# A change to a kernel

A Trainium2 kernel in raw Bass. Each change is traced through the code before it is run; then its result is given, and at the end why.

## The inputs

From the reference program:

~~~python
kernel_name = 'mk_xattn_ffn_d1_seqx_r4_2f1d88'
~~~

The reference program's inputs, by name, type and shape:

~~~text
x: float32 [32, 128, 256]
ctx_1024: float32 [32, 128, 256]
L0_xattn_w_proj: float32 [256, 256]
L0_xattn_b_proj: float32 [256]
L0_ffn_Wr: float32 [8, 256]
L0_ffn_br: float32 [8]
L0_ffn_W1: float32 [8, 1024, 256]
L0_ffn_b1: float32 [8, 1024]
L0_ffn_W2: float32 [8, 256, 1024]
L0_ffn_b2: float32 [8, 256]
~~~

## The kernel

This version passes the check below. Parts that the changes do not touch are left out, as marked.

~~~python
from contextlib import ExitStack
import concourse.bass as bass
from concourse import mybir
P = 128
D = 256
H = 16
DH = D // H
PAIRS = H // 2
NB = 32
TOK = NB * P
E = 8
F = 1024
KC = D // P
FC = F // P
TILES = TOK // P + E - 1
REGION = TOK + P
SPARE = E * REGION
ROW = D + 16
NOWHERE = 1.0e6
SCALE = 1.0 / DH ** 0.5
EPS = 1e-5
F32 = mybir.dt.float32
# ... lines 23 to 26 left out
ALU = mybir.AluOpType
ACT = mybir.ActivationFunctionType
AX = mybir.AxisListType
CONST_COLS = {}
CONST_WIDTH = 0
# ... lines 32 to 36 left out
RING = (("p2", 1), ("p3", 1), ("p0", 0), ("p1", 0), ("q_a", -1), ("q_b", -1), ("n", 3), ("o", 1))
UNROLL = 4
FIRST_A, LAST_A = -5, NB + 4
LOOP_A = (2, 7)
FIRST_F, LAST_F = -3, TILES + 1
LOOP_F = (1, 9)
def uses_before(step):
    return sum(1 for s in range(FIRST_A, step) for _, lag in RING if 0 <= s - lag < NB)
STEADY = uses_before(UNROLL * LOOP_A[0]) - len(RING) * UNROLL * LOOP_A[0]
class Step:
    def __init__(self, round_, place, count):
        self.round, self.place, self.count = round_, place, count
        self.fixed = isinstance(round_, int)
        self.number = UNROLL * round_ + place
    def has(self, lag, least=0):
        return not self.fixed or least <= self.number - lag < self.count
    def item(self, lag):
        return self.number - lag
    def side(self, lag, n=2):
        return (self.place - lag) % n
    def turn(self, lag, n=2):
        return UNROLL // n * self.round + (self.place - lag) // n
    def ring(self, name, back=0):
        at = [n for n, _ in RING].index(name)
        if not self.fixed:
            return self.number * len(RING) + (STEADY - back * len(RING) + at)
        s = self.number - back
        return uses_before(s) + sum(1 for _, lag in RING[:at] if 0 <= s - lag < NB)
    def bank(self, name):
        if self.fixed:
            return self.ring(name) % 2
        return (STEADY + [n for n, _ in RING].index(name)) % 2
def walk(engine, first, last, loop, count, body):
    for s in range(first, UNROLL * loop[0]):
        body(Step(s // UNROLL, s % UNROLL, count))
    with engine.Fori(loop[0], loop[1]) as round_:
        for place in range(UNROLL):
            body(Step(round_, place, count))
    for s in range(UNROLL * loop[1], last + 1):
        body(Step(s // UNROLL, s % UNROLL, count))
def spread(ap, axis, n):
    names = [f"a{i}" for i in range(len(ap.shape))]
    inner = names[:axis] + [f"(o {names[axis]})"] + names[axis + 1:]
    out = names[:axis] + ["o", names[axis]] + names[axis + 1:]
    v = ap.rearrange(" ".join(inner) + " -> " + " ".join(out), o=1)
    shape = list(v.shape)
    shape[axis] = n
    return v.to_broadcast(shape)
def repeat_last(ap, n):
    names = [f"a{i}" for i in range(len(ap.shape))]
    v = ap.rearrange(" ".join(names[:-1] + [f"({names[-1]} o)"]) + " -> " + " ".join(names + ["o"]), o=1)
    return v.to_broadcast(list(ap.shape) + [n])
def build(nc, x, ctx_rows, ctx_heads, w_proj_t, b_proj, wr_t, b_r, experts, b1_cols, b2, consts, out):
    routed = nc.dram_tensor("routed", (SPARE + P, ROW), F32).ap()
    x_rows = x.rearrange("b t d -> (b t) d")
    out_rows = out.rearrange("b t d -> (b t) d")
    with ExitStack() as ctx:
        def sb(name, shape, dt, where=None):
            return (where or ctx).enter_context(nc.sbuf_tensor(name, shape, dt))
        def sem(name):
            return ctx.enter_context(nc.semaphore(name))
        def sems(name):
            return [sem(f"{name}{i}") for i in range(2)]
        psum_s = [ctx.enter_context(nc.psum_tensor(f"scores{h}", [P, PAIRS, P], F32)) for h in range(2)]
        psum_r = [ctx.enter_context(nc.psum_tensor(f"transfer{i}", [P, 512], F32)) for i in range(2)]
        psum_m = [ctx.enter_context(nc.psum_tensor(f"sums{i}", [P, 512], F32)) for i in range(2)]
        cst = sb("cst", [P, CONST_WIDTH], F32)
        def const(name):
            a, b = CONST_COLS[name]
            return cst[:, a:b]
        ident = const("ident")
        before = sb("before", [P, P], BF16)
        ones_bf = sb("ones_bf", [P, P], BF16)
        b_proj_parts = sb("b_proj_parts", [P, D], BF16)
        w_proj_sb = sb("w_proj_sb", [P, KC, D], F32)
        wr_sb = sb("wr_sb", [P, KC, E], F32)
        b1_sb = sb("b1_sb", [P, E, FC], F32)
        w_sb = sb("w_sb", [P, 4 * E, F], F32)
        taken = sb("taken", [P, E], BF16)
# ... lines 116 to 122 left out
        stats1, root1, shift1, norm1 = sem("stats1"), sem("root1"), sem("shift1"), sem("norm1")
        q_lo = sem("q_lo")
        k_neg, k_split, k_ready = sem("k_neg"), sem("k_split"), sem("k_ready")
        scores_done = sems("scores_done")
        row_max = sem("row_max")
        shifted_done = sems("shifted_done")
        ring_full, ring_read = sem("ring_full"), sem("ring_read")
        pv_done, pv_read, back_done = sem("pv_done"), sem("pv_read"), sem("back_done")
        recip_done, o_done = sem("recip_done"), sem("o_done")
        proj_done, x2_done = sem("proj_done"), sem("x2_done")
        stats2, root2, shift2, norm2 = sem("stats2"), sem("root2"), sem("shift2"), sem("norm2")
        logits_done, logits_read = sem("logits_done"), sem("logits_read")
        choice, hot_done = sem("choice"), sem("hot_done")
        rank_done, taken_done, place, place_done = sem("rank_done"), sem("taken_done"), sem("place"), sem("place_done")
        number_set = sem("number_set")
        CHAIN = 3
        CONSTS_IN = 16 * 6
        CONSTS_SET = 7
        NUMBERS = 9
        SMALL = 384
        QUAD = 4
        a = ExitStack()
        with a:
# ... lines 146 to 163 left out
            x2n_t = sb("x2n_t", [P, KC, P], F32, a)
# ... lines 165 to 170 left out
            recip = sb("recip", [P, H], F32, a)
            logits = sb("logits", [P, E], F32, a)
            top = sb("top", [P, E], F32, a)
            top_at = sb("top_at", [P, E], U32, a)
            top_f = sb("top_f", [P, 1], F32, a)
# ... lines 176 to 183 left out
                def step(s):
                    if s.has(-1, 1):
                        sp.wait_ge(scores_done[1], s.item(-1))
                    elif s.has(-1):
                        sp.wait_ge(consts_set, CONSTS_SET)
                    elif s.has(0):
                        sp.wait_ge(pv_done, s.item(0) - 1)
                    if s.has(0):
                        p = s.side(0)
                        sp.dma_start(v_one[p][:, :, :].rearrange("p h e -> p (h e)"), ctx_rows[bass.ds(s.item(0) * P, P), :]).then_inc(v_in[p], 16)
                    if s.has(-1):
                        p = s.side(-1)
                        sp.wait_ge(k_split, s.item(-1) + 1)
                        for h in range(2):
                            sp.dma_start(k_t[64 * h:64 * h + 64, :, h, :].bitcast(F32), k_parts[p][64 * h:64 * h + 64, :, :].bitcast(F32)).then_inc(k_ready, 16)
                    if s.has(-5):
                        p = s.side(-5, 4)
                        if s.has(-5, 4):
                            sp.wait_ge(norm1, s.item(-5) - 3)
                        sp.dma_start(x_sb[p][:, :], x_rows[bass.ds(s.item(-5) * P, P), :]).then_inc(x_in[p], 16)
                    if s.has(1):
                        p = s.side(1)
                        if s.has(1, 2):
                            sp.wait_ge(x2_done, s.item(1) - 1)
                        sp.dma_start(xr_sb[p][:, :], x_rows[bass.ds(s.item(1) * P, P), :]).then_inc(xr_in[p], 16)
                    if s.has(-4):
                        p = s.side(-4)
                        if s.has(-4, 2):
                            sp.wait_ge(k_split, s.item(-4) - 1)
                        for h in range(2):
                            sp.dma_start(k_raw[p][64 * h:64 * h + 64, :, :],
                                         spread(ctx_heads[bass.ds(s.item(-4), 1), h].rearrange("b d j s -> (b d) (j s)"), 0, 4)
                                         ).then_inc(k_in[p], 16)
                    if s.has(0):
                        sp.dma_start(w_sb[:, bass.ds(s.item(0), 1), :].rearrange("p c f -> p (c f)"),
                                     experts[bass.ds(s.item(0), 1)].rearrange("c p f -> (c p) f")).then_inc(experts_in, 16)
                walk(sp, FIRST_A, LAST_A, (LOOP_A[0], LOOP_A[1] - 1), NB, step)
            @block.gpsimd
            def _(pool):
                pool.memset(pad[:, :], 0.0).then_inc(number_set, 1)
                for p in range(4):
                    pool.memset(row[p][:, D:ROW], 0.0).then_inc(number_set, 1)
                pool.wait_ge(consts_in, CONSTS_IN)
                pool.wait_ge(number_set, 5)
                pool.memset(pad[:, D:D + 1], NOWHERE).then_inc(consts_set, 1)
                for p in range(4):
                    pool.tensor_scalar(row[p][:, D:D + 1], const("lane"), float((p - UNROLL) * P), None, ALU.add).then_inc(number_set, 1)
                def step(s):
                    if s.has(3):
                        p = s.side(3)
                        pool.wait_ge(stats2, CHAIN * (s.item(3) + 1))
                        if s.has(3, 2):
                            pool.wait_ge(norm2, s.item(3) - 1)
                        pool.tensor_tensor(rs2[p][:, :], ve2[p][:, :], const("power"), ALU.pow).then_inc(root2, 1)
                    if s.has(-3):
                        q = s.side(-3)
                        pool.wait_ge(stats1, CHAIN * (s.item(-3) + 1))
                        if s.has(-3, 2):
                            pool.wait_ge(norm1, s.item(-3) - 1)
                        pool.tensor_tensor(rs1[q][:, :], ve1[q][:, :], const("power"), ALU.pow).then_inc(root1, 1)
                    if s.has(3):
                        pool.wait_ge(root2, s.item(3) + 1)
                    if s.has(-3):
                        pool.wait_ge(root1, s.item(-3) + 1)
                    if s.has(3):
                        r = s.side(3, 4)
                        if s.has(3, 4):
                            pool.wait_ge(row_out[r], 16 * s.turn(3, 4))
                        else:
                            pool.wait_ge(number_set, 6 + r)
                        pool.tensor_tensor(row[r][:, D:D + 1], row[r][:, D:D + 1], const("round"), ALU.add).then_inc(number_set, 1)
                        pool.tensor_scalar(nm2[p][:, :], mv2[p][:, 0:1], rs2[p][:, 0:1], -1.0, ALU.mult, ALU.mult).then_inc(shift2, 1)
                    if s.has(-3):
                        pool.tensor_scalar(nm1[q][:, :], mv1[q][:, 0:1], rs1[q][:, 0:1], -1.0, ALU.mult, ALU.mult).then_inc(shift1, 1)
                    if s.has(-2):
                        p = s.side(-2)
                        pool.wait_ge(k_neg, s.item(-2) + 1)
                        pool.tensor_tensor(k_parts[p][:, :, :], k_raw[p][:, :, :], k_parts[p][:, :, :].bitcast(F32), ALU.add
                                           ).then_inc(k_split, 1)
                        pool.wait_ge(norm1, s.item(-2) + 1)
                        lo = [q_parts[p][:, :, c, 1, :] for c in range(2)]
                        hi = [q_parts[p][:, :, c, 0, :] for c in range(2)]
                        x_heads = xn[:, :].rearrange("p (h d) -> p h d", h=H)
                        pool.tensor_tensor(lo[0], x_heads, hi[0], ALU.subtract).then_inc(q_lo, 1)
                    if s.has(5):
                        pool.wait_ge(number_set, NUMBERS + s.item(5) + 1)
                        pool.wait_ge(place_done, s.item(5) + 1)
                    if s.has(-2):
                        pool.tensor_tensor(lo[1], x_heads, hi[1], ALU.subtract).then_inc(q_lo, 1)
                    if s.has(5):
                        r = s.side(5, 4)
                        pool.indirect_dma_start(
                            out=routed, out_offset=bass.IndirectOffsetOnAxis(ap=spot_i[r][:, 0:1], axis=0),
                            in_=row[r][:, :], in_offset=None).then_inc(row_out[r], 16)
                walk(pool, FIRST_A, LAST_A, LOOP_A, NB, step)
                for p in range(4):
# ... lines 280 to 282 left out
            def _(act):
                act.dma_start(b_proj_sb[:, :], spread(b_proj, 0, P)).then_inc(consts_in, 16)
                act.dma_start(w_proj_sb[:, :, :], w_proj_t.rearrange("(c p) n -> p c n", p=P)).then_inc(consts_in, 16)
                act.dma_start(wr_sb[:, :, :], wr_t.rearrange("(c p) n -> p c n", p=P)).then_inc(consts_in, 16)
                act.dma_start(b_r_sb[:, :], spread(b_r, 0, P)).then_inc(consts_in, 16)
                act.dma_start(b1_sb[:, :, :], b1_cols).then_inc(consts_in, 16)
                act.wait_ge(consts_set, CONSTS_SET)
                act.dma_start(routed[SPARE:SPARE + P, :], pad[:, :]).then_inc(spare_written, 16)
                def read_ring(s, name, out, func, scale=1.0):
                    n = s.ring(name)
                    act.wait_ge(ring_full, n + 1)
                    src = psum_r[s.bank(name)][:, 0:out.free_size()]
                    if len(out.shape) == 3:
                        src = src.rearrange("p (c t) -> p c t", c=out.shape[1])
                    act.activation(out, src, func, scale=scale).then_inc(ring_read, 1)
                def step(s):
                    if s.has(1):
                        if s.has(1, 1):
                            act.wait_ge(pv_done, s.item(1))
                        for n in range(2, 4):
                            read_ring(s, f"p{n}", p_t[:, 4 * n:4 * n + 4, :], ACT.Exp, scale=SCALE)
                    if s.has(3):
                        p, r = s.side(3), s.side(3, 4)
                        act.wait_ge(shift2, s.item(3) + 1)
                        if s.has(3, 1):
                            act.wait_ge(ring_full, s.ring("n", 1) + 1)
                        act.activation(x2n[:, :], row[r][:, 0:D], ACT.Identity, bias=nm2[p][:, 0:1], scale=rs2[p][:, 0:1]).then_inc(norm2, 1)
                    if s.has(-2):
                        p, r = s.side(-2), s.side(-2, 4)
                        act.wait_ge(shift1, s.item(-2) + 1)
                        if s.has(-2, 2):
                            act.wait_ge(ring_full, s.ring("q_b", 1) + 1)
                        act.activation(q_parts[p][:, :, :, 0, :].bitcast(F32R),
                                       spread(x_sb[r][:, :].rearrange("p (h d) -> p h d", h=H), 2, 2),
                                       ACT.Identity, bias=nm1[p][:, 0:1], scale=rs1[p][:, 0:1])
                        if s.has(-2, 1):
                            act.wait_ge(q_lo, 2 * s.item(-2))
                        act.activation(xn[:, :], x_sb[r][:, :], ACT.Identity, bias=nm1[p][:, 0:1], scale=rs1[p][:, 0:1]).then_inc(norm1, 1)
                    if s.has(1):
                        act.wait_ge(pv_done, s.item(1) + 1)
                        if s.has(1, 1):
                            act.wait_ge(back_done, s.item(1))
                        act.activation(pv_t[:, :, :], psum_m[0][:, :].rearrange("p (g t) -> p g t", t=P), ACT.Copy).then_inc(pv_read, 1)
                    if s.has(0):
                        for n in range(2):
                            read_ring(s, f"p{n}", p_t[:, 4 * n:4 * n + 4, :], ACT.Exp, scale=SCALE)
                    if s.has(-1):
                        if s.has(-1, 1):
                            act.wait_ge(scores_done[1], s.item(-1))
                        for n, name in enumerate(("q_a", "q_b")):
                            read_ring(s, name, q_t[:, 4 * n:4 * n + 4, :], ACT.Copy)
                    if s.has(3):
                        if s.has(3, 1):
                            act.wait_ge(logits_done, s.item(3))
                        read_ring(s, "n", x2n_t[:, :, :], ACT.Copy)
                    if s.has(1):
                        if s.has(1, 1):
                            act.wait_ge(proj_done, s.item(1))
                        read_ring(s, "o", o_t[:, :, :], ACT.Copy)
                    if s.has(-3):
                        p = s.side(-3)
                        act.wait_ge(k_in[p], 32 * (s.turn(-3) + 1))
                        if s.has(-3, 2):
                            act.wait_ge(k_ready, 32 * (s.item(-3) - 1))
                        act.activation(k_parts[p][:, :, :], k_raw[p][:, :, :], ACT.Copy, scale=const("minus_hi")).then_inc(k_neg, 1)
                walk(act, FIRST_A, LAST_A, LOOP_A, NB, step)
            @block.tensor
            def _(pe):
                pe.wait_ge(consts_in, CONSTS_IN)
                pe.wait_ge(consts_set, CONSTS_SET)
                def transposes(s, name, parts):
                    n = s.ring(name)
                    if not s.fixed or n >= 2:
                        pe.wait_ge(ring_read, n - 1)
                    for c, part in enumerate(parts):
                        last = pe.transpose(psum_r[s.bank(name)][:, P * c:P * c + P], part, ident)
                    last.then_inc(ring_full, 1)
                def scores(s, half):
                    if s.has(-1, 1):
                        pe.wait_ge(shifted_done[half], s.item(-1))
                    for j in range(PAIRS // 2):
                        pair = PAIRS // 2 * half + j
                        last = pe.matmul(psum_s[half][:, 2 * j:2 * j + 2, :], q_t[:, pair, :], k_t[:, pair, :, :],
                                         start=True, stop=True)
                    last.then_inc(scores_done[half], 1)
                def step(s):
                    small = psum_m[1][:, SMALL:SMALL + 2 * E]
                    if s.has(1):
                        pe.wait_ge(shifted_done[1], s.item(1) + 1)
                        for n in range(2, 4):
                            transposes(s, f"p{n}", [shifted[1][:, 4 * n - 8 + j, :] for j in range(4)])
                    if s.has(2):
                        pe.wait_ge(o_done, s.item(2) + 1)
                    if s.has(5):
                        b = s.item(5)
                        pe.wait_ge(hot_done, b + 1)
                        if s.has(5, 1):
                            pe.wait_ge(taken_done, b)
                            pe.wait_ge(place, b)
                        pe.matmul(small[:, 0:E], before[:, :], hot[s.side(5)][:, :], start=True, stop=False)
                        pe.matmul(small[:, 0:E], ones_bf[:, :], taken[:, :], start=False, stop=True).then_inc(rank_done, 1)
                    if s.has(4):
                        pe.wait_ge(ring_read, s.ring("n", 1) + 1)
                        if s.has(4, 1):
                            pe.wait_ge(logits_read, s.item(4))
                        for c in range(KC):
                            last = pe.matmul(small[:, E:2 * E], x2n_t[:, c, :], wr_sb[:, c, :], start=(c == 0), stop=(c == KC - 1))
                        last.then_inc(logits_done, 1)
                    if s.has(2):
                        pe.wait_ge(ring_read, s.ring("o", 1) + 1)
                        pe.matmul(psum_m[1][:, 0:D], ones_bf[:, :], b_proj_parts[:, :], start=True, stop=False)
                        for c in range(KC):
                            last = pe.matmul(psum_m[1][:, 0:D], o_t[:, c, :], w_proj_sb[:, c, :], start=False, stop=(c == KC - 1))
                        last.then_inc(proj_done, 1)
                    if s.has(1):
                        b = s.item(1)
                        pe.wait_ge(ring_read, s.ring("p3") + 1)
                        pe.wait_ge(v_in[s.side(1)], 16 * (s.turn(1) + 1))
                        if s.has(1, 1):
                            pe.wait_ge(pv_read, b)
                        for h in range(H):
                            j, g = h % QUAD, h // QUAD
                            last = pe.matmul(psum_m[0][32 * j:32 * j + DH + 1, P * g:P * g + P], v_one[s.side(1)][:, h, :], p_t[:, h, :],
                                             start=True, stop=True)
                        last.then_inc(pv_done, 1)
                    if s.has(0):
                        pe.wait_ge(shifted_done[0], s.item(0) + 1)
                        for n in range(2):
                            transposes(s, f"p{n}", [shifted[0][:, 4 * n + j, :] for j in range(4)])
                    if s.has(1):
                        pe.wait_ge(pv_read, s.item(1) + 1)
                        if s.has(2):
                            pe.wait_ge(x2_done, s.item(2) + 1)
                        if s.has(4):
                            pe.wait_ge(logits_read, s.item(4) + 1)
                        if s.has(5):
                            pe.wait_ge(place, s.item(5) + 1)
                        for g in range(H // QUAD):
                            last = pe.transpose(psum_m[1][:, P * g:P * g + P], pv_t[:, g, :], ident)
                        last.then_inc(back_done, 1)
                    if s.has(-1):
                        pe.wait_ge(q_lo, 2 * (s.item(-1) + 1))
# ... lines 425 to 430 left out
                    if s.has(-1):
                        pe.wait_ge(ring_read, s.ring("q_b") + 1)
                        pe.wait_ge(k_ready, 32 * (s.item(-1) + 1))
                        scores(s, 0)
                    if s.has(1):
                        pe.wait_ge(o_done, s.item(1) + 1)
                        flat = o_sb[:, :, :].rearrange("p h d -> p (h d)")
                        transposes(s, "o", [flat[:, P * c:P * c + P] for c in range(KC)])
                    if s.has(-1):
                        scores(s, 1)
                walk(pe, FIRST_A, LAST_A, LOOP_A, NB, step)
            @block.vector
            def _(dve):
                dve.memset(k_t[:, :, :, :].bitcast(F32), 0.0).then_inc(consts_set, 1)
                dve.memset(psum_m[0][:, :], 0.0).then_inc(consts_set, 1)
                dve.memset(ones_bf[:, :], 1.0).then_inc(consts_set, 1)
                dve.wait_ge(consts_in, CONSTS_IN)
                dve.tensor_copy(before[:, :], const("before")).then_inc(consts_set, 1)
                dve.tensor_copy(taken[:, :], const("taken_first")).then_inc(consts_set, 1)
                split, rest, kept = sem("split"), o_sb[:, :, :].rearrange("p h d -> p (h d)"), xr_sb[1][:, :]
                dve.tensor_copy(b_proj_parts[:, :], b_proj_sb[:, :]).then_inc(split, 1)
# ... lines 452 to 466 left out
                def largest(s, half):
                    b = s.item(0)
                    dve.wait_ge(scores_done[half], b + 1)
                    if s.has(0, 1):
                        dve.wait_ge(shifted_done[half], b)
                    dve.tensor_reduce(smax[:, 8 * half:8 * half + 8], psum_s[half][:, :, :], AX.X, ALU.max).then_inc(row_max, 1)
                def shift(s, half):
                    b = s.item(0)
                    dve.wait_ge(row_max, 2 * b + half + 1)
                    if s.has(0, 1):
                        dve.wait_ge(ring_full, (s.ring("p3") if half else s.ring("p1", 1)) + 1)
                    dve.tensor_tensor(shifted[half][:, :, :], psum_s[half][:, :, :],
                                      repeat_last(smax[:, 8 * half:8 * half + 8], P), ALU.subtract).then_inc(shifted_done[half], 1)
                def step(s):
                    small = psum_m[1][:, SMALL:SMALL + 2 * E]
# ... lines 482 to 484 left out
                        largest(s, 0)
                    if nw:
                        dve.wait_ge(x_in[s.side(-4, 4)], 16 * (s.turn(-4, 4) + 1))
                        if s.has(-4, 1):
                            dve.wait_ge(stats1, CHAIN * bw)
                        dve.bn_stats(st1[:, :], x_sb[s.side(-4, 4)][:, :]).then_inc(stats1, 1)
                    if n0:
                        shift(s, 0)
                    if n2:
                        r2 = s.side(2, 4)
                        dve.wait_ge(proj_done, b2_ + 1)
                        dve.wait_ge(xr_in[s.side(2)], 16 * (s.turn(2) + 1))
                        if s.has(2, 4):
                            dve.wait_ge(row_out[r2], 16 * s.turn(2, 4))
                        dve.tensor_tensor(row[r2][:, 0:D], psum_m[1][:, 0:D], xr_sb[s.side(2)][:, :], ALU.add).then_inc(x2_done, 1)
                    if n4:
                        dve.wait_ge(logits_done, b4 + 1)
                    if n5:
                        h5 = hot[s.side(5)][:, :]
                        dve.wait_ge(rank_done, b5 + 1)
                        if s.has(5, 1):
                            dve.wait_ge(place_done, b5)
                        dve.tensor_tensor_reduce(spot_x[:, :], small[:, 0:E], h5, 1.0, 0.0, ALU.mult, ALU.add,
                                                 spot_f[:, :]).then_inc(place, 1)
                    if n4:
                        if s.has(4, 1):
                            dve.wait_ge(choice, 3 * b4)
                            dve.wait_ge(hot_done, b4)
                        dve.tensor_tensor(logits[:, :], small[:, E:2 * E], b_r_sb[:, :], ALU.add).then_inc(logits_read, 1)
                    if n2:
                        dve.wait_ge(x2_done, b2_ + 1)
                        if s.has(2, 1):
                            dve.wait_ge(stats2, CHAIN * b2_)
                        dve.bn_stats(st2[:, :], row[r2][:, 0:D]).then_inc(stats2, 1)
                    if n4:
                        dve.wait_ge(logits_read, b4 + 1)
                    if n5:
                        dve.tensor_tensor(taken[:, :], taken[:, :], h5, ALU.add).then_inc(taken_done, 1)
                    if n4:
                        dve.max(top[:, :], logits[:, :]).then_inc(choice, 1)
                        dve.wait_ge(choice, 3 * b4 + 1)
                    if n5:
                        dve.wait_ge(place, b5 + 1)
                        dve.tensor_scalar(spot_i[s.side(5, 4)][:, :], spot_f[:, :], float(E // 2 * REGION), None, ALU.add).then_inc(place_done, 1)
                    if n4:
                        dve.max_index(top_at[:, :], top[:, :], logits[:, :]).then_inc(choice, 1)
                    if nw:
                        dve.wait_ge(stats1, CHAIN * bw + 1)
                        if s.has(-4, 2):
                            dve.wait_ge(shift1, bw - 1)
                    if n2:
                        dve.wait_ge(stats2, CHAIN * b2_ + 1)
                        if s.has(2, 2):
                            dve.wait_ge(shift2, b2_ - 1)
                    if n0:
                        largest(s, 1)
                    if n4:
                        dve.wait_ge(choice, 3 * b4 + 2)
                        dve.tensor_copy(top_f[:, :], top_at[:, 0:1]).then_inc(choice, 1)
                    if n2:
                        dve.bn_aggr(mv2[s.side(2)][:, :], st2[:, :]).then_inc(stats2, 1)
                    if nw:
                        dve.bn_aggr(mv1[s.side(-4)][:, :], st1[:, :]).then_inc(stats1, 1)
                    if n4:
                        dve.wait_ge(choice, 3 * b4 + 3)
                        dve.tensor_scalar(hot[s.side(4)][:, :], const("expert"), top_f[:, 0:1], None, ALU.is_equal).then_inc(hot_done, 1)
                    if n2:
                        dve.wait_ge(stats2, CHAIN * b2_ + 2)
                        dve.tensor_scalar(ve2[s.side(2)][:, :], mv2[s.side(2)][:, 1:2], EPS, None, ALU.add).then_inc(stats2, 1)
                    if n1:
                        sums = psum_m[1][:, :].rearrange("p (h e) -> p h e", h=H)
                        dve.wait_ge(back_done, b1_ + 1)
                        if s.has(1, 1):
                            dve.wait_ge(o_done, b1_)
                        dve.reciprocal(recip[:, :], sums[:, :, DH]).then_inc(recip_done, 1)
                    if nw:
                        dve.wait_ge(stats1, CHAIN * bw + 2)
                        dve.tensor_scalar(ve1[s.side(-4)][:, :], mv1[s.side(-4)][:, 1:2], EPS, None, ALU.add).then_inc(stats1, 1)
                    if n1:
                        dve.wait_ge(recip_done, b1_ + 1)
                        if s.has(1, 1):
                            dve.wait_ge(ring_full, s.ring("o", 1) + 1)
                        dve.tensor_tensor(o_sb[:, :, :], sums[:, :, 0:DH], repeat_last(recip[:, :], DH), ALU.mult).then_inc(o_done, 1)
                    if n0:
                        shift(s, 1)
                walk(dve, FIRST_A, LAST_A, LOOP_A, NB, step)
        with ExitStack() as f:
# ... lines 572 to 613 left out
            def _(sp):
                sp.dma_start(b2_sb[:, :, :].rearrange("p e d -> p (e d)"), spread(b2, 0, P)).then_inc(b2_in, 16)
                sp.wait_ge(pads_out, 16 * E)
                sp.wait_ge(tables, 2)
                def step(s):
                    if s.has(-3):
                        p = s.side(-3, 4)
                        row = sp.value_load(tile_row[0:1, bass.ds(s.item(-3), 1)], min_val=0, max_val=SPARE)
                        if s.has(-3, 4):
                            sp.wait_ge(t_kept, 2 * (s.item(-3) - 3))
                        sp.dma_start(t_in[p][:, :], routed[bass.ds(row, P), :]).then_inc(t_loaded[p], 16)
                walk(sp, FIRST_F, LAST_F, LOOP_F, TILES, step)
            @block.gpsimd
            def _(pool):
# ... lines 628 to 632 left out
                def step(s):
                    if s.has(2):
                        pool.wait_ge(y_read, 2 * (s.item(2) + 1))
                    if s.has(-2):
                        pool.wait_ge(t_ln, (CHAIN + 1) * s.item(-2) + CHAIN)
                        pool.tensor_tensor(rs[:, :], ve[:, :], const("power"), ALU.pow).then_inc(t_root, 1)
                    if s.has(2):
                        p = s.side(2)
                        pool.indirect_dma_start(
                            out=out_rows, out_offset=bass.IndirectOffsetOnAxis(ap=t_id[p][:, 0:1], axis=0),
                            in_=t_out[p][:, :], in_offset=None, bounds_check=TOK - 1, oob_is_err=False).then_inc(t_done[p], 16)
                walk(pool, FIRST_F, LAST_F, LOOP_F, TILES, step)
                for p in range(2):
# ... lines 646 to 648 left out
                def step(s):
                    if s.has(-1):
                        p = s.side(-1)
                        act.wait_ge(t_turned, s.item(-1) + 1)
                        if s.has(-1, 2):
                            act.wait_ge(hid_done, 2 * (s.item(-1) - 1))
                        act.activation(t_nt[p][:, :, :], psum_r[p][:, 0:D].rearrange("p (c t) -> p c t", c=KC), ACT.Copy).then_inc(t_turned_read, 1)
                    if s.has(0):
                        p = s.side(0)
                        act.wait_ge(b1_set, s.item(0) + 1)
                        if s.has(0, 2):
                            act.wait_ge(y_done, s.item(0) - 1)
                        for c in range(FC):
                            if c % 4 == 0:
                                act.wait_ge(hid_done, 2 * s.item(0) + c // 4 + 1)
                            act.activation(hid[p][:, c, :], psum_s[p][:, c, :], ACT.Relu, bias=b1_now[p][:, c:c + 1]).then_inc(hid_read, 1)
# ... lines 665 to 670 left out
                def step(s):
                    if s.has(-1):
                        b, p = s.item(-1), s.side(-1)
                        pe.wait_ge(t_ln, (CHAIN + 1) * (b + 1))
                        if s.has(-1, 2):
                            pe.wait_ge(t_turned_read, b - 1)
                        for c in range(KC):
                            last = pe.transpose(psum_r[p][:, P * c:P * c + P], t_n[p][:, P * c:P * c + P], ident)
                        last.then_inc(t_turned, 1)
                    if s.has(1):
                        b, p = s.item(1), s.side(1)
                        e = pe.value_load(tile_expert[0:1, bass.ds(b, 1)], min_val=0, max_val=E - 1)
                        if s.has(1, 2):
                            pe.wait_ge(y_read, 2 * (b - 1))
                        else:
                            pe.wait_ge(plan, 1)
                        for c in range(FC):
                            if c % 4 == 0:
                                pe.wait_ge(hid_read, FC * b + c + 4)
                            w2 = w_sb[:, bass.ds(4 * e + 2 + c // 4, 1), D * (c % 4):D * (c % 4 + 1)].rearrange("p a d -> p (a d)")
                            last = pe.matmul(psum_m[p][:, 0:D], hid[p][:, c, :], w2, start=(c == 0), stop=(c == FC - 1))
                        last.then_inc(y_done, 1)
                    if s.has(0):
                        b, p = s.item(0), s.side(0)
                        pe.wait_ge(t_turned_read, b + 1)
                        pe.wait_ge(w1_set, b + 1)
                        if s.has(0, 2):
                            pe.wait_ge(hid_read, FC * (b - 1))
                        for c in range(FC):
                            for k in range(KC):
                                last = pe.matmul(psum_s[p][:, c, :], w_now[p][:, k, P * c:P * c + P], t_nt[p][:, k, :],
                                                 start=(k == 0), stop=(k == KC - 1))
                            if c % 4 == 3:
                                last.then_inc(hid_done, 1)
# ... lines 705 to 708 left out
                def then(ins):
                    ins.then_inc(plan, 1)
                    at[0] += 1
                    dve.wait_ge(plan, at[0])
# ... lines 713 to 736 left out
                def step(s):
                    if s.has(-2):
                        b, p, p4 = s.item(-2), s.side(-2), s.side(-2, 4)
                        base = (CHAIN + 1) * b
                        dve.wait_ge(t_loaded[p4], 16 * (s.turn(-2, 4) + 1))
                        if s.has(-2, 1):
                            dve.wait_ge(t_ln, base)
                        dve.bn_stats(st[:, :], t_in[p4][:, 0:D]).then_inc(t_ln, 1)
                        dve.wait_ge(t_ln, base + 1)
                    if s.has(-1):
                        q = s.side(-1)
                        e = dve.value_load(tile_expert[0:1, bass.ds(s.item(-1), 1)], min_val=0, max_val=E - 1)
                        if s.has(-1, 2):
                            dve.wait_ge(hid_done, 2 * (s.item(-1) - 1))
                        dve.tensor_copy(w_now[q][:, :, :], w_sb[:, bass.ds(4 * e, 2), :]).then_inc(w1_set, 1)
                    if s.has(-2):
                        dve.bn_aggr(mv[:, :], st[:, :]).then_inc(t_ln, 1)
                        dve.wait_ge(t_ln, base + 2)
                        dve.tensor_scalar(ve[:, :], mv[:, 1:2], EPS, None, ALU.add).then_inc(t_ln, 1)
                    if s.has(0):
                        r, r4 = s.side(0), s.side(0, 4)
                        e0 = dve.value_load(tile_expert[0:1, bass.ds(s.item(0), 1)], min_val=0, max_val=E - 1)
                        if s.has(0, 2):
                            dve.wait_ge(y_read, 2 * (s.item(0) - 1))
                        dve.tensor_tensor(t_res[r][:, 0:D], t_in[r4][:, 0:D], b2_sb[:, bass.ds(e0, 1), :].rearrange("p a d -> p (a d)"),
                                          ALU.add).then_inc(t_kept, 1)
                        dve.tensor_copy(t_res[r][:, D:D + 1], t_in[r4][:, D:D + 1]).then_inc(t_kept, 1)
                    if s.has(-2):
                        dve.wait_ge(t_root, b + 1)
                        if s.has(-2, 2):
                            dve.wait_ge(t_turned, b - 1)
                        dve.tensor_scalar(t_n[p][:, :], t_in[p4][:, 0:D], mv[:, 0:1], rs[:, 0:1], ALU.subtract, ALU.mult).then_inc(t_ln, 1)
                    if s.has(1):
                        q = s.side(1)
                        dve.wait_ge(y_done, s.item(1) + 1)
                        if s.has(1, 2):
                            dve.wait_ge(t_done[q], 16 * s.turn(1))
                        dve.wait_ge(t_kept, 2 * (s.item(1) + 1))
                        dve.tensor_tensor(t_out[q][:, :], psum_m[q][:, 0:D], t_res[q][:, 0:D], ALU.add).then_inc(y_read, 1)
                        dve.tensor_copy(t_id[q][:, :], t_res[q][:, D:D + 1]).then_inc(y_read, 1)
                    if s.has(-1):
                        if s.has(-1, 2):
                            dve.wait_ge(hid_read, FC * (s.item(-1) - 1))
                        dve.tensor_copy(b1_now[s.side(-1)][:, :], b1_sb[:, bass.ds(e, 1), :].rearrange("p a c -> p (a c)")).then_inc(b1_set, 1)
# ... lines 781 to 784 left out
    def put(name, value):
        a, b = CONST_COLS[name]
        t[:, a:b] = value
# ... lines 788 to 805 left out
def kernel(x, ctx_1024, L0_xattn_w_proj, L0_xattn_b_proj, L0_ffn_Wr, L0_ffn_br, L0_ffn_W1, L0_ffn_b1, L0_ffn_W2, L0_ffn_b2):
# ... lines 807 to 829 left out
    args = [nc.dram_tensor(k, v.shape, mybir.dt.from_np(v.dtype), kind="ExternalInput").ap() for k, v in arrays.items()]
    out = nc.dram_tensor("out", (NB, P, D), F32, kind="ExternalOutput").ap()
# ... lines 832 to 835 left out
~~~

## The check

Each version is built for the chip and then run in the instruction-level simulator with its race detector on. The run must end, and the outputs must be finite and agree with the reference within bounds. A version can fail by a data race, a semaphore race, a deadlock, NaN or inf, wrong values, a read of memory that it has not written, or a refusal by the build. The simulator fills memory that was never written with NaN and refuses most reads of bytes that still belong to an earlier tile.

## Change 1, to the kernel above

~~~diff
--- before.py
+++ after.py
@@ -297,52 +297,42 @@
                     act.activation(out, src, func, scale=scale).then_inc(ring_read, 1)
                 def step(s):
                     if s.has(1):
-                        if s.has(1, 1):
-                            act.wait_ge(pv_done, s.item(1))
                         for n in range(2, 4):
                             read_ring(s, f"p{n}", p_t[:, 4 * n:4 * n + 4, :], ACT.Exp, scale=SCALE)
                     if s.has(3):
                         p, r = s.side(3), s.side(3, 4)
                         act.wait_ge(shift2, s.item(3) + 1)
-                        if s.has(3, 1):
+                        if s.has(3, 1) and not s.has(1):
                             act.wait_ge(ring_full, s.ring("n", 1) + 1)
                         act.activation(x2n[:, :], row[r][:, 0:D], ACT.Identity, bias=nm2[p][:, 0:1], scale=rs2[p][:, 0:1]).then_inc(norm2, 1)
                     if s.has(-2):
                         p, r = s.side(-2), s.side(-2, 4)
                         act.wait_ge(shift1, s.item(-2) + 1)
-                        if s.has(-2, 2):
+                        if s.has(-2, 2) and not s.has(1):
                             act.wait_ge(ring_full, s.ring("q_b", 1) + 1)
                         act.activation(q_parts[p][:, :, :, 0, :].bitcast(F32R),
                                        spread(x_sb[r][:, :].rearrange("p (h d) -> p h d", h=H), 2, 2),
                                        ACT.Identity, bias=nm1[p][:, 0:1], scale=rs1[p][:, 0:1])
-                        if s.has(-2, 1):
+                        if s.has(-2, 1) and not s.has(3):
                             act.wait_ge(q_lo, 2 * s.item(-2))
                         act.activation(xn[:, :], x_sb[r][:, :], ACT.Identity, bias=nm1[p][:, 0:1], scale=rs1[p][:, 0:1]).then_inc(norm1, 1)
                     if s.has(1):
                         act.wait_ge(pv_done, s.item(1) + 1)
-                        if s.has(1, 1):
-                            act.wait_ge(back_done, s.item(1))
                         act.activation(pv_t[:, :, :], psum_m[0][:, :].rearrange("p (g t) -> p g t", t=P), ACT.Copy).then_inc(pv_read, 1)
                     if s.has(0):
                         for n in range(2):
                             read_ring(s, f"p{n}", p_t[:, 4 * n:4 * n + 4, :], ACT.Exp, scale=SCALE)
                     if s.has(-1):
-                        if s.has(-1, 1):
-                            act.wait_ge(scores_done[1], s.item(-1))
                         for n, name in enumerate(("q_a", "q_b")):
                             read_ring(s, name, q_t[:, 4 * n:4 * n + 4, :], ACT.Copy)
                     if s.has(3):
-                        if s.has(3, 1):
-                            act.wait_ge(logits_done, s.item(3))
                         read_ring(s, "n", x2n_t[:, :, :], ACT.Copy)
                     if s.has(1):
-                        if s.has(1, 1):
-                            act.wait_ge(proj_done, s.item(1))
                         read_ring(s, "o", o_t[:, :, :], ACT.Copy)
                     if s.has(-3):
                         p = s.side(-3)
                         act.wait_ge(k_in[p], 32 * (s.turn(-3) + 1))
-                        if s.has(-3, 2):
+                        if s.has(-3, 2) and not s.has(1):
                             act.wait_ge(k_ready, 32 * (s.item(-3) - 1))
                         act.activation(k_parts[p][:, :, :], k_raw[p][:, :, :], ACT.Copy, scale=const("minus_hi")).then_inc(k_neg, 1)
                 walk(act, FIRST_A, LAST_A, LOOP_A, NB, step)
@@ -358,7 +348,7 @@
                         last = pe.transpose(psum_r[s.bank(name)][:, P * c:P * c + P], part, ident)
                     last.then_inc(ring_full, 1)
                 def scores(s, half):
-                    if s.has(-1, 1):
+                    if s.has(-1, 1) and half == 1:
                         pe.wait_ge(shifted_done[half], s.item(-1))
                     for j in range(PAIRS // 2):
                         pair = PAIRS // 2 * half + j
@@ -368,26 +358,10 @@
                 def step(s):
                     small = psum_m[1][:, SMALL:SMALL + 2 * E]
                     if s.has(1):
-                        pe.wait_ge(shifted_done[1], s.item(1) + 1)
+                        if not s.has(0):
+                            pe.wait_ge(shifted_done[1], s.item(1) + 1)
                         for n in range(2, 4):
                             transposes(s, f"p{n}", [shifted[1][:, 4 * n - 8 + j, :] for j in range(4)])
-                    if s.has(2):
-                        pe.wait_ge(o_done, s.item(2) + 1)
-                    if s.has(5):
-                        b = s.item(5)
-                        pe.wait_ge(hot_done, b + 1)
-                        if s.has(5, 1):
-                            pe.wait_ge(taken_done, b)
-                            pe.wait_ge(place, b)
-                        pe.matmul(small[:, 0:E], before[:, :], hot[s.side(5)][:, :], start=True, stop=False)
-                        pe.matmul(small[:, 0:E], ones_bf[:, :], taken[:, :], start=False, stop=True).then_inc(rank_done, 1)
-                    if s.has(4):
-                        pe.wait_ge(ring_read, s.ring("n", 1) + 1)
-                        if s.has(4, 1):
-                            pe.wait_ge(logits_read, s.item(4))
-                        for c in range(KC):
-                            last = pe.matmul(small[:, E:2 * E], x2n_t[:, c, :], wr_sb[:, c, :], start=(c == 0), stop=(c == KC - 1))
-                        last.then_inc(logits_done, 1)
                     if s.has(2):
                         pe.wait_ge(ring_read, s.ring("o", 1) + 1)
                         pe.matmul(psum_m[1][:, 0:D], ones_bf[:, :], b_proj_parts[:, :], start=True, stop=False)
@@ -398,8 +372,6 @@
                         b = s.item(1)
                         pe.wait_ge(ring_read, s.ring("p3") + 1)
                         pe.wait_ge(v_in[s.side(1)], 16 * (s.turn(1) + 1))
-                        if s.has(1, 1):
-                            pe.wait_ge(pv_read, b)
                         for h in range(H):
                             j, g = h % QUAD, h // QUAD
                             last = pe.matmul(psum_m[0][32 * j:32 * j + DH + 1, P * g:P * g + P], v_one[s.side(1)][:, h, :], p_t[:, h, :],
@@ -411,12 +383,10 @@
                             transposes(s, f"p{n}", [shifted[0][:, 4 * n + j, :] for j in range(4)])
                     if s.has(1):
                         pe.wait_ge(pv_read, s.item(1) + 1)
-                        if s.has(2):
-                            pe.wait_ge(x2_done, s.item(2) + 1)
                         if s.has(4):
                             pe.wait_ge(logits_read, s.item(4) + 1)
-                        if s.has(5):
-                            pe.wait_ge(place, s.item(5) + 1)
+                        elif s.has(2):
+                            pe.wait_ge(x2_done, s.item(2) + 1)
                         for g in range(H // QUAD):
                             last = pe.transpose(psum_m[1][:, P * g:P * g + P], pv_t[:, g, :], ident)
                         last.then_inc(back_done, 1)
@@ -436,6 +406,18 @@
                         pe.wait_ge(o_done, s.item(1) + 1)
                         flat = o_sb[:, :, :].rearrange("p h d -> p (h d)")
                         transposes(s, "o", [flat[:, P * c:P * c + P] for c in range(KC)])
+                    if s.has(4):
+                        b = s.item(4)
+                        pe.wait_ge(hot_done, b + 1)
+                        pe.matmul(small[:, 0:E], before[:, :], hot[s.side(4)][:, :], start=True, stop=False)
+                        pe.matmul(small[:, 0:E], ones_bf[:, :], taken[:, :], start=False, stop=True).then_inc(rank_done, 1)
+                    if s.has(3):
+                        pe.wait_ge(ring_read, s.ring("n") + 1)
+                        if s.has(3, 1) and not s.has(1):
+                            pe.wait_ge(logits_read, s.item(3))
+                        for c in range(KC):
+                            last = pe.matmul(small[:, E:2 * E], x2n_t[:, c, :], wr_sb[:, c, :], start=(c == 0), stop=(c == KC - 1))
+                        last.then_inc(logits_done, 1)
                     if s.has(-1):
                         scores(s, 1)
                 walk(pe, FIRST_A, LAST_A, LOOP_A, NB, step)
@@ -467,14 +449,12 @@
                 def largest(s, half):
                     b = s.item(0)
                     dve.wait_ge(scores_done[half], b + 1)
-                    if s.has(0, 1):
-                        dve.wait_ge(shifted_done[half], b)
                     dve.tensor_reduce(smax[:, 8 * half:8 * half + 8], psum_s[half][:, :, :], AX.X, ALU.max).then_inc(row_max, 1)
                 def shift(s, half):
                     b = s.item(0)
                     dve.wait_ge(row_max, 2 * b + half + 1)
-                    if s.has(0, 1):
-                        dve.wait_ge(ring_full, (s.ring("p3") if half else s.ring("p1", 1)) + 1)
+                    if s.has(0, 1) and half == 1 and not s.has(2):
+                        dve.wait_ge(ring_full, s.ring("p3") + 1)
                     dve.tensor_tensor(shifted[half][:, :, :], psum_s[half][:, :, :],
                                       repeat_last(smax[:, 8 * half:8 * half + 8], P), ALU.subtract).then_inc(shifted_done[half], 1)
                 def step(s):
@@ -485,7 +465,7 @@
                         largest(s, 0)
                     if nw:
                         dve.wait_ge(x_in[s.side(-4, 4)], 16 * (s.turn(-4, 4) + 1))
-                        if s.has(-4, 1):
+                        if s.has(-4, 1) and not s.has(0, 1):
                             dve.wait_ge(stats1, CHAIN * bw)
                         dve.bn_stats(st1[:, :], x_sb[s.side(-4, 4)][:, :]).then_inc(stats1, 1)
                     if n0:
@@ -502,68 +482,67 @@
                     if n5:
                         h5 = hot[s.side(5)][:, :]
                         dve.wait_ge(rank_done, b5 + 1)
-                        if s.has(5, 1):
+                        if s.has(5, 1) and not n0:
                             dve.wait_ge(place_done, b5)
                         dve.tensor_tensor_reduce(spot_x[:, :], small[:, 0:E], h5, 1.0, 0.0, ALU.mult, ALU.add,
                                                  spot_f[:, :]).then_inc(place, 1)
                     if n4:
-                        if s.has(4, 1):
-                            dve.wait_ge(choice, 3 * b4)
+                        if s.has(4, 1) and not n0:
                             dve.wait_ge(hot_done, b4)
                         dve.tensor_tensor(logits[:, :], small[:, E:2 * E], b_r_sb[:, :], ALU.add).then_inc(logits_read, 1)
-                    if n2:
-                        dve.wait_ge(x2_done, b2_ + 1)
-                        if s.has(2, 1):
-                            dve.wait_ge(stats2, CHAIN * b2_)
-                        dve.bn_stats(st2[:, :], row[r2][:, 0:D]).then_inc(stats2, 1)
                     if n4:
                         dve.wait_ge(logits_read, b4 + 1)
+                    if n2:
+                        if not n4:
+                            dve.wait_ge(x2_done, b2_ + 1)
+                        dve.bn_stats(st2[:, :], row[r2][:, 0:D]).then_inc(stats2, 1)
                     if n5:
                         dve.tensor_tensor(taken[:, :], taken[:, :], h5, ALU.add).then_inc(taken_done, 1)
                     if n4:
                         dve.max(top[:, :], logits[:, :]).then_inc(choice, 1)
                         dve.wait_ge(choice, 3 * b4 + 1)
                     if n5:
-                        dve.wait_ge(place, b5 + 1)
+                        if not n4:
+                            dve.wait_ge(place, b5 + 1)
                         dve.tensor_scalar(spot_i[s.side(5, 4)][:, :], spot_f[:, :], float(E // 2 * REGION), None, ALU.add).then_inc(place_done, 1)
                     if n4:
                         dve.max_index(top_at[:, :], top[:, :], logits[:, :]).then_inc(choice, 1)
                     if nw:
-                        dve.wait_ge(stats1, CHAIN * bw + 1)
-                        if s.has(-4, 2):
+                        if not n4:
+                            dve.wait_ge(stats1, CHAIN * bw + 1)
+                        if s.has(-4, 2) and not s.has(2, 4):
                             dve.wait_ge(shift1, bw - 1)
                     if n2:
-                        dve.wait_ge(stats2, CHAIN * b2_ + 1)
-                        if s.has(2, 2):
+                        if not n4:
+                            dve.wait_ge(stats2, CHAIN * b2_ + 1)
+                        if s.has(2, 2) and not s.has(2, 4):
                             dve.wait_ge(shift2, b2_ - 1)
                     if n0:
                         largest(s, 1)
-                    if n4:
-                        dve.wait_ge(choice, 3 * b4 + 2)
-                        dve.tensor_copy(top_f[:, :], top_at[:, 0:1]).then_inc(choice, 1)
                     if n2:
                         dve.bn_aggr(mv2[s.side(2)][:, :], st2[:, :]).then_inc(stats2, 1)
                     if nw:
                         dve.bn_aggr(mv1[s.side(-4)][:, :], st1[:, :]).then_inc(stats1, 1)
                     if n4:
+                        dve.wait_ge(choice, 3 * b4 + 2)
+                        dve.tensor_copy(top_f[:, :], top_at[:, 0:1]).then_inc(choice, 1)
+                    if n1:
+                        sums = psum_m[1][:, :].rearrange("p (h e) -> p h e", h=H)
+                        dve.wait_ge(back_done, b1_ + 1)
+                        dve.reciprocal(recip[:, :], sums[:, :, DH]).then_inc(recip_done, 1)
+                    if n4:
                         dve.wait_ge(choice, 3 * b4 + 3)
                         dve.tensor_scalar(hot[s.side(4)][:, :], const("expert"), top_f[:, 0:1], None, ALU.is_equal).then_inc(hot_done, 1)
                     if n2:
-                        dve.wait_ge(stats2, CHAIN * b2_ + 2)
+                        if not n4:
+                            dve.wait_ge(stats2, CHAIN * b2_ + 2)
                         dve.tensor_scalar(ve2[s.side(2)][:, :], mv2[s.side(2)][:, 1:2], EPS, None, ALU.add).then_inc(stats2, 1)
-                    if n1:
-                        sums = psum_m[1][:, :].rearrange("p (h e) -> p h e", h=H)
-                        dve.wait_ge(back_done, b1_ + 1)
-                        if s.has(1, 1):
-                            dve.wait_ge(o_done, b1_)
-                        dve.reciprocal(recip[:, :], sums[:, :, DH]).then_inc(recip_done, 1)
                     if nw:
-                        dve.wait_ge(stats1, CHAIN * bw + 2)
+                        if not n4:
+                            dve.wait_ge(stats1, CHAIN * bw + 2)
                         dve.tensor_scalar(ve1[s.side(-4)][:, :], mv1[s.side(-4)][:, 1:2], EPS, None, ALU.add).then_inc(stats1, 1)
                     if n1:
                         dve.wait_ge(recip_done, b1_ + 1)
-                        if s.has(1, 1):
-                            dve.wait_ge(ring_full, s.ring("o", 1) + 1)
                         dve.tensor_tensor(o_sb[:, :, :], sums[:, :, 0:DH], repeat_last(recip[:, :], DH), ALU.mult).then_inc(o_done, 1)
                     if n0:
                         shift(s, 1)
~~~

### Trace

1. Hunks in order.
- ACT: drops `pv_done`, `back_done`, `scores_done[1]`, `logits_done`, `proj_done` waits. The `ring_full` waits ("n", "q_b") and `k_ready` are kept only when `not s.has(1)`, `q_lo` only when `not s.has(3)`. Buffers: `p_t`, `x2n`, `q_parts`, `xn`, `pv_t`, `q_t`, `x2n_t`, `o_t`, `k_parts`.
- PE `scores`: the `shifted_done[0]` wait goes (`psum_s[0]`).
- PE step head: `shifted_done[1]` only when `not s.has(0)`. The `o_done` wait, the rank block and the logits block are removed, with their waits `hot_done`, `taken_done`, `place`, `ring_read`, `logits_read`.
- PE pv: `pv_read` goes (`psum_m[0]`).
- PE back transposes: `place` goes, `x2_done` becomes `elif` (`psum_m[1]`).
- PE step tail: rank at lag 4 and logits at lag 3, into `small` of `psum_m[1]`.
- DVE `largest`, `shift`: `shifted_done` and `ring_full` waits thinned (`smax`, `shifted`).
- DVE step: same-engine waits thinned or reordered, `shift1` and `shift2` kept only when `not s.has(2, 4)`, and `o_done` and `ring_full` "o" dropped (among the buffers `st1`, `st2`, `mv`, `logits`, `top`, `spot_f`, `recip`, `o_sb`).

The DVE step head (`n0`, `nw`, `b4`) and PE lines 425-430 (the q and "n" transposes) are left out.

2. Completion order. The Trainium skill, "PSUM — Partial Sum Buffer", states that ScalarE, VectorE and GpSimdE queues are strict FIFO and matmuls complete in program order. It also makes two engines in one bank and quadrant an error even at disjoint columns. An increment on a later PE, ACT or DVE instruction is therefore taken to cover earlier ones. That page states completion order outright only for matmuls.

3. ACT waits, middle step s=10.
- `p_t[8:16]`, written after `ring_full` p2(10): on PE that follows pv(9).
- `p_t[0:8]`: p0(10) follows pv(10).
- `x2n`, `q_parts`: "n"(9) and q_b(9) precede p2(10) in `RING` order.
- `pv_t` after `pv_done>=10`: pv(10) follows back(9).
- `q_t`: q_a(10) follows scores(9,1), the last PE work of step 9.
- `x2n_t`: "n"(10) follows logits(9). In the tail, "n"(34) follows logits(33) in PE order.
- `o_t`: "o"(10) follows proj(10).

PE completion order covers each overwrite.

4. `k_parts` without `k_ready`. ACT at s=10 writes item 13. The last reader is the `k_t` DMA of item 11, needing `k_ready>=32*12`. PE waits `k_ready>=32*(11+1)` before scores(10,0), then issues "o"(10), which ACT has just awaited. At s=-1 and s=0 the wait is still emitted. The chain through PE holds.

5. `xn` without `q_lo`. ACT at s=10 writes item 12 and needs `q_lo>=24`, from Pool step 9. ACT has waited `shift1>=13`, from Pool step 9, which precedes the subtracts. It has also waited `shift2>=8`, item 7, from Pool step 10, after both subtracts of step 9. The Trainium skill, "GPSIMD Engine Reference", says an instruction completes when all eight cores finish, and each core works through its own partitions in turn. So `shift2` implies `q_lo>=24`. Steps -1 to 2 keep the wait.

6. PE `psum_s`, `shifted`, `psum_m[0]`.
- scores(10,0): PE already waited `shifted_done[0]>=11` before p0(10), and has(-1,1) implies has(0).
- p2(10) needs `shifted_done[1]>=10`. scores(9,1) waited `item(-1)=10`. Step 1 is covered by step 0, step 31 by step 30 (31). At step 31 has(-1) is false, and step 32 has `not s.has(0)`, so it waits 32.
- pv(10): `pv_read>=9` was awaited before back(9).

None of these loses its guard.

7. Bank `psum_m[1]`, PE order per step: proj, back, rank, logits. Is any PE write unordered with a DVE read?
- proj(10) against DVE's `sums` reads of step 9: PE waited `o_done>=9` before "o"(9). At step 33 that wait came in step 32.
- back(10) waits `logits_read>=7`. On DVE the logits add follows the x2 add and the `tensor_tensor_reduce` of step 10, so those reads are finished. Steps 2 and 3 use `x2_done`.
- rank(10), logits(10): after `o_done>=10`, later than every DVE read of the bank in step 10.
- DVE step 11 reads `small` only after `proj_done` (under n2), so proj(11) is complete. Proj's `start=True` clears bits, not data, so columns 384-399 survive. The next PE write is back(11), guarded as above.
- Tail: step 33 has no back. rank(33) waits `hot_done>=30`, from DVE step 33, after its x2, reduce and logits reads. Step 34 has no proj. DVE(34) waits `logits_done>=31`, which follows rank(33). rank(34) waits `hot_done>=31`. logits(34) is item 31, rank(35) is item 31, and DVE(36) waits `rank_done>=32`.
- Head: logits(3) is item 0, read by DVE(4) after `proj_done>=3` and `logits_done>=1`.

The PE groups do not interleave, so no sum loses its written-bits.

8. `taken` and `hot`. rank of item 6 (step 10) needs items 0-5 added. DVE(10) adds item 5 before `hot_done>=7`. The add of item 6 in DVE(11) follows `rank_done>=7`. `hot[side]` for item 8 is rewritten in step 12, after that wait. The values match the old schedule.

9. DVE same-engine hazards. The Trainium skill, "VectorE: DVE Perf Modes", warns that a same-engine read-after-write needs a semaphore. Here each dropped wait must be covered by another wait that implies the earlier instruction is complete, such as a wait on a later DVE instruction or a chain through another engine.
- `bn_stats(st2)`: `logits_read` comes from an instruction after the x2 add.
- `spot_i`, both `bn_aggr`: `choice>=3*b4+1` comes from `max`, after the reduce and both `bn_stats`.
- `ve2`, `ve1`: `choice>=3*b4+3` comes from the `top_f` copy, now placed after both `bn_aggr`.
- Without n4 (steps up to 3, and 36) the original waits remain.
- Overwrites of `st1`, `spot_f`, `logits`: `shift(s,0)` waited `row_max` from this step, and `not n0` restores the waits.
- `st2`, step 33 without n0: the waits on `hot_done` and `logits_read` postdate `bn_aggr(32)`.
- `smax[0:8]`: `recip_done` or `row_max` of the previous step postdates shift(s-1,0). `smax[8:16]`: `row_max` half 0 of this step postdates shift(s-1,1).
- `recip`: `back_done` follows PE's `o_done` wait from the previous step.

Every case has a covering wait.

10. DVE cross-engine.
- `shifted[0]` at step 10 needs p1(9). `scores_done[0]>=11` is scores(9,0), later on PE.
- `shifted[1]` needs p3(10). `proj_done>=9` follows it, and step 1 keeps the wait.
- `o_sb`: `back_done` of step 10 follows "o"(9).
- `mv2` and `mv1` at step 10 need `shift2>=7` and `shift1>=13`, both from Pool step 9. DVE waits `row_out[r2]` for item 4, whose DMA Pool issues at the end of step 9 after `number_set>=9+4+1=14`. That count is the add of step 7, so it does not itself cover step 9.
- Second chain: DVE(10) waits `proj_done>=9`, PE waited `ring_read` "o"(9), and ACT(9) waited only `shift2>=7-1`. Correction: item(3)=6 at step 9 gives `shift2>=7`, which covers `mv2`. For `shift1`, ACT(9) waited 12, but PE(9) waited `q_lo>=22` (step 8). `logits_done` adds nothing later. PE waited `ring_read` p3(10) only before pv(10). So `shift1>=13` before `bn_aggr(mv1)` rests on the `row_out` DMA alone. The Trainium skill does not say whether a Pool-issued DMA starts only after earlier Pool instructions complete.

11. Deadlock? rank(10) needs `hot_done` from DVE(10), which needs `back_done`, earlier on PE. logits(10) needs ACT "n"(10), which needs only an earlier transpose. shift(10,1) needs no PE work after back(10). No cycle appears.

12. Weighing. No value, build or deadlock fault was found. The riskiest access is `bn_aggr(mv1)` overwriting what Pool's `nm1` instruction reads. It is closed only by `dve.wait_ge(row_out[r2], ...)`, through a DMA queued behind that instruction, while every other dropped wait has a compute chain. The detector may not count that queue position as completion, so a data race there, first at step 6, is the likelier result.

Verdict before the run: it fails with a data race (chance of passing: 42 in 100).

### Result

The version failed with a data race.

~~~text
RaceCondition: Single-core race (core 0)
WRITE(mv10) without proper synchronization with prior op READ(mv10) which is Pool instruction #63, but this WRITE is only synchronized with Pool instructions through #62.
Prior Instruction I-583 :  PL TensorScalarPtr out=[dt.float32@nm10_set:[[1, 128], [1, 1]]] in=[dt.float32@mv10_set:[[2, 128], [1, 1]], dt.float32@rs10_set:[[1, 128], [1, 1]], -1] op0=AluOpType.mult reverse0=False op1=AluOpType.mult reverse1=False apply_transpose=False is_tensor_scalar_addr=False is_scalar_tensor_tensor=False is_tensor_tensor_scan=False negate_second_output=False  update:S[shift1]++1
Current Instruction I-3143 : DVE BNStatsAggregate out=[dt.float32@mv10_set:[[2, 128], [1, 2]]] in=[dt.float32@st1_set:[[6, 128], [1, 6]]]  update:S[stats1]++1
~~~

## Trying a fix

Steps 10 and 12 of the trace found this. `mv10` is `mv1[0]`; Pool #63 is the `nm1` instruction, and #62, the last one covered, is likely the `nm2` instruction before it. `row_out` supplies no order for #63, so `bn_aggr` needs its `shift1` wait back.

~~~diff
--- before.py
+++ after.py
@@ -511,5 +511,5 @@
                         if not n4:
                             dve.wait_ge(stats1, CHAIN * bw + 1)
-                        if s.has(-4, 2) and not s.has(2, 4):
+                        if s.has(-4, 2):
                             dve.wait_ge(shift1, bw - 1)
                     if n2:
~~~

At step 6, `bw` is 10, so the wait asks for `shift1>=9`, the increment of the `nm1` instruction for item 8. That Pool work precedes the DMA already awaited through `row_out`, so no new cycle should arise. The `shift2` wait can stay dropped: `proj_done` leads through PE and ACT to the needed count. The remaining risk is a later access, in the steady loop or the tail, that the first race hid. Chance of passing: 82 in 100.

The patched version passed the check.

The run confirms that `shift1` was the missing order and that no second race shows; it was not run on a chip. The patch cures the fault and gives up one dropped wait, while `shift2` stays dropped from step 6 on. The wait could also stand directly before `bn_aggr(mv1[s.side(-4)][:, :], st1[:, :])`.

## Why change 1 failed

The message shows the rule: completion of a Pool-issued DMA does not count as completion of the Pool compute queued before it, unless Pool waited for that compute, or executed an explicit drain after it, before it issued the DMA. Before the change, DVE waited on the reader's own increment, `shift1`. The Trainium skill, "GPSIMD Engine Reference", says consecutive Pool instructions are no barrier between cores and that a pair of cores writes the descriptors, but not whether a Pool-issued DMA starts only after earlier Pool instructions complete.

The trace in hindsight. Step 10 decided it: `shift1>=13` before `bn_aggr(mv1)` "rests on the `row_out` DMA alone". Step 12 placed the first race at step 6, which fits the message. One figure in step 10 was false, "`shift2>=7-1`"; the value is 7, and the step corrected it.

Step 9 gave a false reason for `st1`: `bn_stats(st1)` is issued before `shift(s, 0)`, so that `row_max` wait cannot cover it. The overwrite is covered by the previous step's wait after `bn_aggr(mv1)`: `choice>=3*b4+3` under `n4`, otherwise `stats1>=CHAIN*bw+2`.

The result settles the open doubt for the checker. The patched version leaves the waits of steps 3 to 9 dropped, and also `shift2` from step 6 on, so the checker accepts those orders. Steps 7 to 10 took the meaning of the names `n0` to `n5`, `nw`, `bw` and `b1_` to `b5` from left-out lines, and the try did the same for `bw`. Step 3 did so for the q and "n" transposes.

To carry over. When a wait on a Pool compute semaphore is dropped because a later Pool-issued DMA is already awaited, check that some chain still reaches that instruction's own increment at the needed count, or the increment of a later Pool compute instruction, as `shift2` does for `q_lo` in step 5. A chain that ends at an earlier Pool instruction, or passes only through a DMA that Pool issued without waiting for the compute or an explicit drain, leaves the overwrite unordered for the checker.
